# A change to a kernel

A Trainium2 kernel in raw Bass. Each change is traced through the code before it is run; then its result is given, and at the end why.

## The kernel

This version passes the check below. Parts that the changes do not touch are left out, as marked.

~~~python
import concourse.bass as bass
import numpy as np
from concourse import mybir
from contextlib import ExitStack
F32 = mybir.dt.float32
F16 = mybir.dt.float16
I32 = mybir.dt.int32
U32 = mybir.dt.uint32
ALU = mybir.AluOpType
ACT = mybir.ActivationFunctionType
AX = mybir.AxisListType
P = 128
T = 1024
NT = T // P
D = 256
DC = D // P
HALF = 512
# ... lines 18 to 23 left out
CAP = int(np.ceil(1.25 * T / E0))
SLOTS = E0 * CAP
ST = SLOTS // P
ROUTE_SCALE = 2.5
IS = 256
# ... lines 29 to 31 left out
HID = 704
# ... lines 33 to 41 left out
        self.engine, self.done, self.count = engine, done, 0
# ... lines 43 to 53 left out
    env.update(ident=ident, ident16=ident16)
    done = env["sem"]("ident_done")
    with nc.Block() as block:
        @block.gpsimd
        def _(pool):
            chain = Chain(pool, done)
            for m in (ident, ident16):
                chain(pool.memset(m[:, :], 0.0))
                chain(pool.affine_select(out=m[:, :], in_=m[:, :], compare_op=ALU.not_equal, fill=1.0,
                                         base=0, pattern=[[-1, P]], channel_multiplier=1))
# ... lines 64 to 69 left out
def mixture_masks(nc, env, sb):
# ... lines 71 to 74 left out
    env.update(ones16=ones16, upper16=upper16, steps=steps, slot_expert=slot_expert)
    done = env["sem"]("masks_done")
    def fill(pool):
# ... lines 78 to 83 left out
        band(pool, chain, slot_expert[:, :, :], 0, [[P, ST], [-CAP, E0]], 1, CAP)
# ... lines 85 to 88 left out
    env.update(spread=spread, gather_h=gather_h)
    done = env["sem"]("head_masks_done")
# ... lines 91 to 95 left out
def layer_norm(nc, env, tag, x, xn, xnT, interleaved=False, loads=None, side=None, stats=None,
               squares=None):
    sem, ident, psum = env["sem"], env["ident"], env["psum"]
    with ExitStack() as local:
        if stats is None:
            raw = local.enter_context(nc.sbuf_tensor(tag + "_stats", [P, NT, 6], F32))
            mv = local.enter_context(nc.sbuf_tensor(tag + "_mv", [P, NT, 2], F32))
# ... lines 103 to 109 left out
        with nc.Block() as block:
# ... lines 111 to 115 left out
            def _(dve):
                if stats is None:
                    for n in range(NT):
                        if n % X_TILES == 0:
                            dve.wait_ge(env["x_loaded"][n // X_TILES], 16)
                        dve.bn_stats(raw[:, n, :], x[:, n, :]).then_inc(stats_done, 1)
                    for n in range(NT):
                        dve.wait_ge(stats_done, n + 1)
                        dve.bn_aggr(mv[:, n, :], raw[:, n, :]).then_inc(mv_done, 1)
                    dve.wait_ge(mv_done, NT)
                dve.tensor_scalar(var[:, :], mv[:, :, 1], LN_EPS, None, ALU.add).then_inc(var_ready, 1)
                dve.wait_ge(std_ready, 1)
                dve.reciprocal(inv[:, :], std[:, :]).then_inc(inv_done, 1)
                dve.wait_ge(inv_done, 1)
                for n in range(NT):
                    dve.tensor_scalar(xn[:, n, :], x[:, n, :], mv[:, n, 0:1], inv[:, n:n + 1],
                                      ALU.subtract, ALU.mult).then_inc(xn_ready, 1)
            @block.scalar
            def _(act):
                act.wait_ge(var_ready, 1)
                act.activation(std[:, :], var[:, :], ACT.Sqrt).then_inc(std_ready, 1)
                for n in range(NT):
                    act.wait_ge(xT_ready, n + 1)
                    act.activation(xnT[:, :, n * P:(n + 1) * P],
                                   psum[:, n % 2, 0:D].rearrange("p (c t) -> p c t", c=DC),
                                   ACT.Copy).then_inc(evac_done, 1)
                    if squares:
                        act.wait_ge(xn_ready, n + 1)
                        squares(act, n)
            @block.tensor
            def _(pe):
                for n in range(NT):
                    pe.wait_ge(xn_ready, n + 1)
                    if n >= 2:
                        pe.wait_ge(evac_done, n - 1)
                    for c in range(DC):
                        channels = xn[:, n, c::DC] if interleaved else xn[:, n, c * P:(c + 1) * P]
                        last = pe.transpose(psum[:, n % 2, c * P:(c + 1) * P], channels, ident[:, :])
                    last.then_inc(xT_ready, 1)
# ... lines 155 to 163 left out
def route0(nc, env, router_w, e_bias):
    sem, psum, ident = env["sem"], env["psum"], env["ident"]
    xnT, ones16, upper16, steps = env["xnT"], env["ones16"], env["upper16"], env["steps"]
    member, wk_h, wk_l, xn_h, xn_l = (env[k] for k in ("member", "wk_h", "wk_l", "xn_h", "xn_l"))
    xg_h, xg_l, w_slot, slot_expert = env["xg_h"], env["xg_l"], env["w_slot"], env["slot_expert"]
    with ExitStack() as local:
# ... lines 170 to 180 left out
        wmask = tmp("wmask", [P, ST, E0])
        IC = IS // P
        w3T = env["shared_wT"]
        w3 = [tmp(f"w{i}", [P, 2, D]) for i in range(3)]
        sg, up = env["shared_silu"], env["shared_up"]
# ... lines 186 to 199 left out
        turned = psum[:, 7, 0:DC * E0].rearrange("p (c e) -> p c e", c=DC)
        ws = psum[:, 6, 0:ST * E0].rearrange("p (s e) -> p s e", s=ST)
# ... lines 202 to 207 left out
        with nc.Block() as block:
            @block.sync
            def _(sp):
                for e in range(EB):
                    load_expert(sp, env, e, e)
                for b in range(2):
                    sp.wait_ge(w_ready, b + 1)
                    load_expert(sp, env, EB + b, b)
                sp.wait_ge(xn_split, 1)
                for n in range(NT):
                    sp.wait_ge(member_ready, n + 1)
                    sp.dma_start_transpose(env["turned"][n], member[:, n, :, :].rearrange("p e c -> p (e c)"))\
                      .then_inc(env["members_turned"], 16)
                for b in range(2, EB):
                    sp.wait_ge(w_ready, b + 1)
                    load_expert(sp, env, EB + b, b)
            @block.tensor
            def _(pe):
                pe.wait_ge(loaded[0], 16)
                for c in range(DC):
                    last = pe.transpose(turned[:, c, :], rw[:, c * P:(c + 1) * P], ident[0:E0, 0:E0])
# ... lines 229 to 243 left out
                def shared_gate_up(step):
                    t, ic = step // IC, step % IC
                    if step >= 2:
                        pe.wait_ge(up_done, step - 1)
                    for j in range(2):
                        for c in range(DC):
                            last = pe.matmul(psum[:, 2 * (step % 2) + j, :], w3T[j][:, c, ic * P:(ic + 1) * P],
                                             xnT[:, c, t * HALF:(t + 1) * HALF], start=(c == 0), stop=(c == DC - 1))
                    last.then_inc(gu_ready, 1)
                for step in range(2 * IC - 1):
                    shared_gate_up(step)
# ... lines 255 to 260 left out
                shared_gate_up(2 * IC - 1)
                pe.wait_ge(up_done, 2 * IC - 1)
                pe.wait_ge(xn_split, 1)
                for n in range(NT):
                    pe.wait_ge(member_ready, n + 1)
                    for c, k, bank in pieces:
                        if n == 0 and bank == 2:
                            pe.wait_ge(up_done, 2 * IC)
# ... lines 269 to 276 left out
                for s in range(ST):
# ... lines 278 to 283 left out
            def _(act):
                act.wait_ge(rwT_ready, 1)
                act.activation(rwT[:, :, :], turned, ACT.Copy).then_inc(rwT_done, 1)
                act.wait_ge(logits_ready, 1)
                act.activation(prob[:, :, :], logits, ACT.Sigmoid).then_inc(prob_ready, 1)
                for i in range(3):
                    act.wait_ge(wT_ready, i + 1)
                    act.activation(w3T[i][:, :, :], psum[:, i, :].rearrange("p (c x) -> p c x", c=2),
                                   ACT.Copy).then_inc(wT_done, 1)
                def weights_high(e):
                    act.wait_ge(env["expert_loaded"][e], 48)
                    act.activation(w_h[e][:, :, :], wf[e][:, :, :], ACT.Copy, scale=WSCALE).then_inc(w_high, 1)
                    act.wait_ge(w_high, 2 * e + 1)
                    act.activation(wf[e][:, :, :], wf[e][:, :, :], ACT.Copy, scale=WSCALE).then_inc(w_high, 1)
                for step in range(2 * IC):
                    act.wait_ge(gu_ready, step + 1)
                    bank = 2 * (step % 2)
                    act.activation(sg[step], psum[:, bank, :], ACT.Silu)
                    act.activation(up[step], psum[:, bank + 1, :], ACT.Copy).then_inc(up_done, 1)
                    weights_high(step)
                for e in range(2 * IC, EB):
                    weights_high(e)
                for i, (c, k, bank) in enumerate(pieces):
                    at, size = cuts[k]
                    act.wait_ge(gathered, i + 1)
                    act.activation(xg_h[:, c, at:at + size], psum[:, bank, 0:size], ACT.Copy).then_inc(xg_done, 1)
            @block.gpsimd
            def _(pool):
                def weights_low(e):
                    pool.wait_ge(w_high, 2 * e + 2)
                    pool.tensor_tensor(w_l[e][:, :, :], wf[e][:, :, :], w_h[e][:, :, :], ALU.subtract).then_inc(w_ready, 1)
                xn = env["xn"]
                pool.tensor_copy(xn_h[:, :, :], xn[:, :, :]).then_inc(high_done, 1)
                pool.wait_ge(high_done, 1)
                pool.tensor_tensor(xn_l[:, :, :], xn[:, :, :], xn_h[:, :, :], ALU.subtract).then_inc(xn_split, 1)
                pool.wait_ge(dve_done, MAXIMA)
                weights_low(0)
                pool.wait_ge(dve_done, REPLACED)
                weights_low(1)
                pool.wait_ge(member_ready, NT)
                for e in range(2, EB):
                    weights_low(e)
            @block.vector
            def _(dve):
# ... lines 328 to 330 left out
                chain(dve.tensor_tensor(sc[:, :, :], prob[:, :, :], bcast(bias[:, :], 1, NT), ALU.add))
# ... lines 332 to 334 left out
                chain(dve.tensor_tensor(sums[:, :, :], hi2[:, :, :], lo2[:, :, :], ALU.add))
                chain(dve.tensor_tensor(lo2[:, :, 0], hi2[:, :, 0], hi2[:, :, 1], ALU.add))
# ... lines 337 to 344 left out
                chain(dve.tensor_scalar(es[:, :, 0:E0], es[:, :, 0:E0], 0.0, None, ALU.add))
# ... lines 346 to 349 left out
                chain(dve.tensor_scalar(wsum[:, :], wsum[:, :], 1e-20, None, ALU.add))
# ... lines 351 to 354 left out
                chain(dve.scalar_tensor_tensor(keep[:, :, :], pos, float(CAP), sel[:, :, :], ALU.is_lt, ALU.mult))
                chain(dve.scalar_tensor_tensor(place[:, :, :], pos, 1.0, keep[:, :, :], ALU.add, ALU.mult))
# ... lines 357 to 359 left out
                for n in range(NT):
                    dve.tensor_tensor(member[:, n, :, :], bcast(place[:, n, :], 2, CAP),
# ... lines 362 to 366 left out
                dve.wait_ge(ws_ready, 1)
                dve.tensor_tensor(wmask[:, :, :], ws, slot_expert[:, :, :], ALU.mult).then_inc(wm_done, 1)
                dve.wait_ge(wm_done, 1)
                dve.reduce_sum(w_slot[:, :], wmask[:, :, :], AX.X).then_inc(wm_done, 1)
EB = 8
def load_expert(sp, env, e, b):
    w_gate, w_up, w_down = env["expert_weights"]
    wf, loaded = env["wf"][b], env["expert_loaded"][b]
    for j, src in enumerate((w_gate, w_up)):
        sp.dma_start(wf[:, DC * j:DC * (j + 1), :].rearrange("p c i -> p (c i)"),
                     src[bass.ds(e, 1), :, :].rearrange("o (p c) i -> p (o c i)", p=P)).then_inc(loaded, 16)
    sp.dma_start(wf[:, 2 * DC:, :].rearrange("p c d -> p (c d)"),
                 w_down[bass.ds(e, 1), :, :].rearrange("o i d -> (o i) d")).then_inc(loaded, 16)
def experts0(nc, env):
    sem, psum, xg_h, xg_l, yT, wf, loaded = (env[k] for k in ("sem", "psum", "xg_h", "xg_l", "yT", "wf", "expert_loaded"))
    w_h, w_l, w_ready = (env[k] for k in ("w_h", "w_l", "w_ready"))
    with ExitStack() as local:
        def tmp(name, shape, dt=F32):
            return local.enter_context(nc.sbuf_tensor("e0_" + name, shape, dt))
        BANKS = 4
        sg, hf = ([tmp(f"{n}{b}", [P, CAP]) for b in range(BANKS)] for n in ("sg", "hf"))
# ... lines 388 to 393 stand in the diff
                    e = at - late
                    if 0 <= e < (E0 - EB if prepares else E0):
                        do(e // EB, e % EB)
        with nc.Block() as block:
            @block.sync
            def _(sp):
                for e in range(2 * EB, E0):
                    sp.wait_ge(w_ready, e - EB + 1)
                    load_expert(sp, env, e, e % EB)
            @block.tensor
            def _(pe):
                def gate_up(i, b):
                    pe.wait_ge(w_ready, EB * i + b + 1)
                    slots = bass.ds((EB * i + b) * CAP, CAP)
                    for j in range(2):
                        out = psum[:, b % BANKS, j * CAP:(j + 1) * CAP]
                        for c in range(DC):
                            wh, wl = w_h[b][:, DC * j + c, :], w_l[b][:, DC * j + c, :]
                            pe.matmul(out, wh, xg_h[:, c, slots], start=(c == 0), stop=False)
                            pe.matmul(out, wh, xg_l[:, c, slots], start=False, stop=False)
                            last = pe.matmul(out, wl, xg_h[:, c, slots], start=False, stop=(c == DC - 1))
# ... lines 415 to 429 stand in the diff
                    act.wait_ge(gu_ready, EB * i + b + 1)
                    act.activation(sg[b % BANKS][:, :], psum[:, b % BANKS, 0:CAP], ACT.Silu,
                                   scale=1.0 / WSCALE).then_inc(silu_done, 1)
                def hidden_high(i, b):
                    act.wait_ge(h_ready, EB * i + b + 1)
                    act.activation(h_h[b % BANKS][:, :], hf[b % BANKS][:, :], ACT.Copy).then_inc(hh_ready, 1)
                def next_high(i, b):
# ... lines 437 to 443 stand in the diff
                    dve.wait_ge(silu_done, EB * i + b + 1)
                    dve.scalar_tensor_tensor(hf[b % BANKS][:, :], psum[:, b % BANKS, CAP:2 * CAP], 1.0 / WSCALE,
                                             sg[b % BANKS][:, :], ALU.mult, ALU.mult).then_inc(h_ready, 1)
                def hidden_low(i, b):
                    dve.wait_ge(hh_ready, EB * i + b + 1)
                    dve.tensor_tensor(h_l[b % BANKS][:, :], hf[b % BANKS][:, :], h_h[b % BANKS][:, :],
                                      ALU.subtract).then_inc(hl_ready, 1)
# ... lines 451 to 457 stand in the diff
                    dve.scalar_tensor_tensor(w_l[b][:, :, :], wf[b][:, :, :], WSCALE, w_h[b][:, :, :],
                                             ALU.mult, ALU.subtract).then_inc(w_ready, 1)
# ... lines 460 to 483 stand in the diff
                env["head_weights"].split_first(pool)
            @block.tensor
            def _(pe):
                def turn_rows(s):
                    if s >= 2:
                        pe.wait_ge(yl_done, s - 1)
                    for c in range(DC):
                        last = pe.transpose(psum[:, s % 2, c * P:(c + 1) * P], yT[:, c, s * P:(s + 1) * P], ident[:, :])
                    last.then_inc(y_ready, 1)
# ... lines 493 to 504 stand in the diff
                for s in range(ST):
                    if s + 2 < ST:
                        turn_rows(s + 2)
# ... lines 508 to 521 stand in the diff
                    act.wait_ge(o_done, n + 1)
                    act.activation(gate0[:, n, :], gate0[:, n, :], ACT.Silu)
            @block.vector
            def _(dve):
                for s in range(ST):
                    dve.wait_ge(y_ready, s + 1)
                    dve.tensor_scalar(yw_h[:, s, :], psum[:, s % 2, 0:D], w_slot[:, s:s + 1], None,
                                      ALU.mult).then_inc(yh_done, 1)
                    dve.wait_ge(yh_done, s + 1)
                    dve.scalar_tensor_tensor(yw_l[:, s, :], psum[:, s % 2, 0:D], w_slot[:, s:s + 1], yw_h[:, s, :],
# ... lines 532 to 538 stand in the diff
        def tmp(name, shape, dt=F32):
            return local.enter_context(nc.sbuf_tensor(name, shape, dt))
        env["fill_masks"] = mixture_masks(nc, env, tmp)
        env["member"] = tmp("member", [P, NT, E0, CAP], F16)
        env["wk_h"], env["wk_l"] = tmp("wk_h", [P, NT, E0], F16), tmp("wk_l", [P, NT, E0], F16)
        env["yT"] = tmp("yT", [P, DC, SLOTS])
        env["w_slot"] = tmp("w_slot", [P, ST])
        env["shared_weights"] = [w["L0_ffn_shared_" + k] for k in ("gate", "up", "down")]
        env["shared_wT"] = [tmp(f"shared_wT{i}", [P, 2, D]) for i in range(3)]
        env["shared_hT"] = tmp("shared_hT", [P, IS // P, T])
        xn_h, xn_l = tmp("xn_h", [P, NT, D], F16), tmp("xn_l", [P, NT, D], F16)
        env["xn_h"], env["xn_l"] = xn_h, xn_l
        with ExitStack() as experts:
            def part(name, shape, dt=F32):
                return experts.enter_context(nc.sbuf_tensor(name, shape, dt))
            env["xg_h"], env["xg_l"] = part("xg_h", [P, DC, SLOTS], F16), part("xg_l", [P, DC, SLOTS], F16)
            env["wf"] = [part(f"wf{b}", [P, 3 * DC, P]) for b in range(EB)]
            env["w_h"], env["w_l"] = ([part(f"w{x}{b}", [P, 3 * DC, P], F16) for b in range(EB)] for x in "hl")
            env["members_turned"] = env["sem"]("members_turned")
            env["w_high"], env["w_ready"] = env["sem"]("e0_wh"), env["sem"]("e0_w")
            env["expert_loaded"] = [env["sem"](f"expert_loaded{b}") for b in range(EB)]
            env["expert_weights"] = [w["L0_ffn_" + k] for k in ("W_gate", "W_up", "W_down")]
            silu = nc.alloc_sbuf_tensor_at("r0_sg", [P, 2 * IS // P, HALF], F32, offset=203 * 1024)
            env["shared_silu"] = [silu[:, step, :] for step in range(2 * IS // P)]
            env["shared_up"] = [half[:, c, :].bitcast(F32) for half in (env["xT_h"], env["xT_l"]) for c in range(DC)]
            late = nc.alloc_sbuf_tensor_at("c0_turned", [P, NT - IN_XN, ST, P], F16, offset=211 * 1024)
            rows = env["xn"][:, :, :].rearrange("p n d -> p (n d)").bitcast(F16)
            env["turned"] = [rows[:, n * SLOTS:(n + 1) * SLOTS].rearrange("p (s t) -> p s t", t=P) for n in range(IN_XN)] \
# ... lines 567 to 572 left out
        sem = env["sem"]
# ... lines 574 to 609 left out
        sem = env["sem"]
# ... lines 611 to 670 left out
def attention0(nc, env, w):
    sem, psum, ident = env["sem"], env["psum"], env["ident"]
# ... lines 673 to 680 left out
    VB, PB = 3, 3
# ... lines 682 to 721 left out
    with ExitStack() as local:
# ... lines 723 to 738 left out
        pT = [tmp(f"pT{g}", [P, KT, 2, HALF], F16) for g in range(2)]
# ... lines 740 to 742 left out
        turned = [sem(f"a0_tu{b}") for b in range(PB)]
        (scale_ready, made, high_done, low_done, ss_ready, var_ready, pow_ready, r_ready, qkn_ready, s_ready, max_ready,
         exp_ready, part_ready, share_ready, p_high, p_low, pv_ready, o_high, o_low) = (
            sem("a0_" + s) for s in (
                "sc", "mu", "hi", "lo", "ss", "vr", "pw", "rr", "qn", "s", "mx", "ex", "pa", "sh", "ph", "pl", "pv", "oh", "ol"))
# ... lines 748 to 758 left out
        def tile_high(act, t, m):
            i = QT * t + m
            act.wait_ge(share_ready, i + 1)
            if i >= PB:
                act.wait_ge(turned[i % PB], 16 * (i // PB))
            act.activation(halves[i % PB][:, :, 0, :], ex[m % 2][:, :].rearrange("p (k q) -> p k q", q=P), ACT.Copy,
# ... lines 765 to 770 left out
        def turn_tile(sp, t, m):
# ... lines 772 to 775 left out
            sp.dma_start_transpose(pT[g][:, :, :, cols].rearrange("p k a q -> p (k a) q"),
                                   halves[i % PB][:, :, :, :].rearrange("p k a q -> p (k a q)")).then_inc(turned[i % PB], 16)
        def wait_turned(engine, t, g):
            for i in range(QT * t + 4 * g, QT * t + 4 * g + 4):
                engine.wait_ge(turned[i % PB], 16 * (i // PB + 1))
        def high_outputs(act, t, g):
            act.wait_ge(pv_ready, 2 * t + g + 1)
            act.activation(oT_h[:, t, g * HALF:(g + 1) * HALF], psum[:, O_BANKS[g], :], ACT.Copy, scale=1.0 / PROB).then_inc(o_high, 1)
        def low_outputs(dve, t, g):
            dve.wait_ge(o_high, 2 * t + g + 1)
            low, high = (x[:, t, g * HALF:(g + 1) * HALF] for x in (oT_l, oT_h))
# ... lines 787 to 794 left out
        with nc.Block() as block:
            @block.sync
            def _(sp):
                def load(h):
                    sp.wait_ge(w_ready, h - 1)
                    weights.load(sp, h, h % 2)
                for i, name in enumerate(("L0_attn_q_scale", "L0_attn_k_scale")):
                    sp.dma_start(scales[:, i:i + 1], w[name].rearrange("(p a) -> p a", a=1)).then_inc(scale_loaded[i], 16)
                load(2)
                for k in range(2):
                    later.load(sp, k)
                for t in range(H):
                    turn_tile(sp, t, 0)
                    if t + 3 < H:
                        load(t + 3)
                    turn_tile(sp, t, 1)
                    if t > 0:
                        later.store(sp, t - 1)
                    if 0 < t < later.CHUNKS - 1:
                        later.load(sp, t + 1)
                    turn_tile(sp, t, 2)
                    if t == H - 1:
                        sp.wait_ge(ss_ready, 2 * H)
                        sp.wait_ge(made, unit_count(H - 2, ("side", 1, NS - 1)))
                        later.wait_stored(sp, later.WO_CHUNKS)
                        for part, dst in enumerate(env["wo_halves"]):
                            sp.dma_start(dst.rearrange("p h e -> p (h e)"), env["split_rest"][:, part, 0:H * D])\
                              .then_inc(wo_loaded, 16)
                    for m in range(3, QT):
                        turn_tile(sp, t, m)
                sp.wait_ge(wo_loaded, 32)
# ... lines 826 to 856 left out
            def _(pe):
# ... lines 858 to 872 left out
                def side(t, unit, r):
# ... lines 874 to 885 left out
                    else:
# ... lines 887 to 891 left out
                        for k in range(tiles):
                            n = g * tiles + k
                            dst = out[:, k * cols:(k + 1) * cols]
                            for c in range(DC):
                                xh, xl = (x[:, c, n * P:(n + 1) * P] for x in (xT_h, xT_l))
# ... lines 897 to 901 left out
                def scores(t, m, b, turned):
                    if m == 0:
                        pe.wait_ge(low_done, turned)
# ... lines 905 to 950 left out
            def _(act):
                def side(t, unit, r):
# ... lines 953 to 958 left out
                    if kind == "qk":
# ... lines 960 to 963 left out
                        act.activation(qk[:, two, :, :].rearrange("p n j d -> p (n j d)"), bank, ACT.Copy).then_inc(high_done, 1)
                    elif kind == "turn":
# ... lines 966 to 969 left out
                        act.activation(qkT_h[b][:, j, cols], bank, ACT.Copy, scale=qk_scale[:, j:j + 1]).then_inc(high_done, 1)
# ... lines 971 to 1002 left out
            def _(dve):
                def squares(u, half, copied):
# ... lines 1005 to 1011 left out
                    dve.tensor_scalar(ss[:, cols], ss[:, cols], 1.0 / HD, RMS_EPS0 * WSCALE * WSCALE, ALU.mult,
                                      ALU.add).then_inc(var_ready, 1)
# ... lines 1014 to 1034 left out
                def shares(t, m):
                    dve.wait_ge(exp_ready, QT * t + m + 1)
                    dve.tensor_scalar(part[:, m:m + 1], total[:, m:m + 1], 1.0 / PROB, 0.0, ALU.mult, ALU.add).then_inc(part_ready, 1)
# ... lines 1038 to 1070 left out
class Router1:
    def __init__(self, nc, env, w, keep):
        sem, self.psum = env["sem"], env["psum"]
# ... lines 1074 to 1124 left out
        for out, pattern, base, step in ((self.main_place, [[P, E1]], OVER * P + 1, 0), (self.experts, [[1, E1]], 0, 0), (self.rank, [[0, 1]], 0, 1),
                                         (self.reach, [[0, 1]], P - 1 - SLOTS1, P)):
# ... lines 1127 to 1160 left out
    def find_slots(self, dve):
# ... lines 1162 to 1170 left out
        dve.tensor_scalar(self.slot[:, :, :], self.best_key[:, :, 0:K1], -1.0, None, ALU.add).then_inc(self.slot_ready, 1)
    def find_windows(self, dve):
        chain, some = self.chain, slice(0, OVER)
        start1 = self.start1[some, :]
        extra, extra_upto, before, mine, part = (
            x[:, :] for x in (self.extra, self.extra_upto, self.extra_before, self.mine, self.part))
# ... lines 1177 to 1183 left out
        extra_upto, before = self.extra_upto[some, :], self.extra_before[some, :]
# ... lines 1185 to 1189 left out
        dve.tensor_scalar(self.extra_offset[:, :], self.found[:, 0:1], float(SLOTS1), None, ALU.add).then_inc(self.table_ready, 1)
# ... lines 1191 to 1193 left out
        dve.tensor_scalar(self.main_offset[:, :], self.start1[0:1, :], -1.0, None, ALU.add).then_inc(self.table_ready, 1)
# ... lines 1195 to 1228 left out
class Shared1:
    QUARTERS = SH1 // P
    def __init__(self, nc, env, w, keep):
        sem = env["sem"]
        self.psum, self.xT_h, self.xT_l = env["psum"], env["xT_h"], env["xT_l"]
# ... lines 1234 to 1236 left out
        (self.gu_ready, self.silu_done, self.up_done, self.h_ready, self.hh_ready, self.hl_ready, self.y_ready, self.y_done) = (
            sem("s1_" + s) for s in ("gu", "si", "up", "h", "hh", "hl", "y", "yd"))
# ... lines 1239 to 1243 left out
    def gate_up(self, pe, k):
# ... lines 1245 to 1258 left out
    def silu(self, act, k):
# ... lines 1260 to 1264 left out
        act.activation(self.up[half][:, :], self.psum[:, 5, :], ACT.Copy, scale=1.0 / WSCALE).then_inc(self.up_done, 1)
    def hidden(self, pool, k):
        pool.wait_ge(self.silu_done, k + 1)
        pool.wait_ge(self.up_done, k + 1)
        pool.tensor_tensor(self.up[k % 2][:, :], self.sg[k % 2][:, :], self.up[k % 2][:, :], ALU.mult).then_inc(self.h_ready, 1)
    def high(self, act, k):
        act.wait_ge(self.h_ready, k + 1)
        act.activation(self.h_h[k][:, :], self.up[k % 2][:, :], ACT.Copy).then_inc(self.hh_ready, 1)
# ... lines 1273 to 1277 left out
    def down(self, pe, n):
        pe.wait_ge(self.hl_ready, 2 * self.QUARTERS)
        if n >= 4:
            pe.wait_ge(self.y_done, n - 3)
# ... lines 1282 to 1289 left out
        last.then_inc(self.y_ready, 1)
    def down_done(self, act, n, out):
        act.wait_ge(self.y_ready, n + 1)
        act.activation(out[:, n, :], self.down_slot(n), ACT.Copy, scale=1.0 / WSCALE).then_inc(self.y_done, 1)
class Blocks1:
# ... lines 1295 to 1298 left out
        self.psum, self.table, self.xTs = env["psum"], router.table, xTs
        self.gu_src, self.dn_src = [w["L1_ffn_" + k] for k in ("wg", "wu")], w["L1_ffn_wd"]
        self.y_dram = nc.dram_tensor("block_outputs", [WINDOWS * P, D], F32, kind="Internal").ap()
        sem = env["sem"]
# ... lines 1303 to 1308 left out
        self.laid, self.gu_ready, self.silu_ready, self.h_ready, self.y_ready, self.y_done = (
            sem("e1_" + s) for s in ("la", "gu", "si", "h", "y", "yd"))
# ... lines 1311 to 1327 left out
    def load(self, sp, q):
# ... lines 1329 to 1332 left out
        if q >= self.DOWN:
            sp.wait_ge(self.y_ready, q - self.DOWN + 1)
# ... lines 1335 to 1365 left out
    def gate_up(self, pe, q):
        b, out, at = q % self.LAID, self.gate_bank(q), self.at[q]
        pe.wait_ge(self.laid, 2 * (q + 1))
        if q >= 2:
            pe.wait_ge(self.h_ready, q - 1)
# ... lines 1371 to 1375 left out
    def down(self, pe, q):
        b, k = q % self.DOWN, q % self.HIDDEN
        pe.wait_ge(self.dn_loaded[b], self.loads(q, self.DOWN, 1))
        pe.wait_ge(self.h_ready, q + 1)
        if q:
            pe.wait_ge(self.y_done, q)
# ... lines 1382 to 1384 left out
        last.then_inc(self.y_ready, 1)
    def silu(self, act, q):
        k = q % self.HIDDEN
        act.wait_ge(self.gu_ready, q + 1)
        if q >= self.HIDDEN:
            act.wait_ge(self.h_ready, q - self.HIDDEN + 1)
        act.activation(self.sg[k][F1:2 * F1, :], self.gate_bank(q)[0:F1, 0:2 * P], ACT.Silu).then_inc(self.silu_ready, 1)
    def outputs(self, act, q):
        i, kind = q // 3, q % 3
        b, stored = i % 2, (self.extra_stored if kind == 2 else self.main_stored)
        act.wait_ge(self.y_ready, q + 1)
# ... lines 1396 to 1398 left out
        act.activation(dst, self.psum[:, 2:4, 0:D], ACT.Copy).then_inc(self.y_done, 1)
    def store(self, act, q):
        i, kind = q // 3, q % 3
        b = i % 2
        act.wait_ge(self.y_done, q + 1)
# ... lines 1404 to 1411 left out
    def hidden(self, dve, q):
        k = q % self.HIDDEN
        dve.wait_ge(self.silu_ready, q + 1)
        if q >= self.HIDDEN:
            dve.wait_ge(self.y_ready, q - self.HIDDEN + 1)
# ... lines 1417 to 1420 left out
        last.then_inc(self.h_ready, 1)
def gated_linear_attention(nc, env, w, out):
    sem, psum, ident, ident16, x = env["sem"], env["psum"], env["ident"], env["ident16"], env["x"]
# ... lines 1424 to 1487 left out
    (y_ready, gated_ready, x_ready, stats_done, mv_done, var_ready, std_ready, inv_done, xn_ready, ms_done, rt_done, inv2_done, xr_ready,
     t_ready, xnT_done, xT_high, xT_done, xT_low) = (
        sem("p1_" + s) for s in ("y", "gt", "x", "st", "mv", "va", "sd", "iv", "xn", "ms", "rt", "i2", "xr", "t", "et", "eh", "ex", "el"))
    oT_h, oT_l, gate0, mv = env["oT_h"], env["oT_l"], env["gate0"], env["x1_stats"]
# ... lines 1492 to 1514 left out
    with nc.Block() as block:
        @block.sync
        def _(sp):
            split_stored(sp)
            for i, name in enumerate(("L1_attn_ln1_w", "L1_attn_ln2_w")):
                sp.dma_start(ln[:, i, :], w[name].rearrange("(c p) -> p c", p=P), allow_slow_non_contiguous=True).then_inc(ln_loaded[i], 16)
            for i, (dst, src) in enumerate(loads):
                sp.dma_start(dst[:, :, :], src.rearrange("(c p) n -> p c n", p=P)).then_inc(w_loaded[i], 16)
            router.load(sp)
            sp.dma_start(wg2[:, :], w["L1_attn_Wkg2"]).then_inc(w_loaded[5], 16)
            sp.dma_start(bg2[:, :], w["L1_attn_bkg2"].rearrange("(p a) -> p a", a=1)).then_inc(w_loaded[6], 16)
            sp.dma_start(bg[:, :], w["L1_attn_bg"].rearrange("(a n) -> a n", a=1)).then_inc(w_loaded[7], 16)
            sp.wait_ge(y_ready, NT)
            shared.load(sp)
            router.store_table(sp)
            sp.wait_ge(xs_stored, 16 * NT * K1)
            sp.wait_ge(g_ready, NT // 2)
            for i in range(ROW_BUFFERS):
                load_rows(sp, i)
            sp.wait_ge(o_step, STEPS // 2)
            sp.wait_ge(router.table_loaded, 16)
            for q in range(blocks.RAW):
                blocks.load(sp, q)
        @block.gpsimd
        def _(pool):
            split_stored(pool)
            router.masks(pool)
            fill_head_masks(pool)
            pool.wait_ge(w_loaded[3], 16)
            for c in range(DC):
                pool.tensor_copy(wv_dh[:, c, :].rearrange("p (c d h) -> p c d h", c=2, d=8),
                                 wv[:, c, :].rearrange("p (h c d) -> p c d h", c=2, d=8)).then_inc(wv_ready, 1)
            pool.wait_ge(xn_ready, NT)
            pool.wait_ge(router.slot_ready, 1)
            for i in range(NT * K1):
                scatter(pool, i)
        @block.tensor
        def _(pe):
            def project(n):
# ... lines 1554 to 1563 left out
                last.then_inc(y_ready, 1)
# ... lines 1565 to 1686 left out
        def _(act):
# ... lines 1688 to 1690 left out
            def turned(n):
# ... lines 1692 to 1694 left out
                if n == 0:
                    act.wait_ge(y_ready, 1)
                act.activation(env["xT_h"][:, :, cols], src, ACT.Copy).then_inc(xT_high, 1)
                act.activation(xnT[:, :, cols], src, ACT.Copy).then_inc(xnT_done, 1)
# ... lines 1699 to 1704 left out
            def middle_out(half):
                act.wait_ge(mid_ready, half + 1)
                act.activation(mid[:, half * HALF:(half + 1) * HALF], psum[0:G1, half, :], ACT.Copy).then_inc(mid_done, 1)
# ... lines 1708 to 1733 left out
            act.activation(qT[:, :], two(2), ACT.Copy).then_inc(qk_done, 1)
# ... lines 1735 to 1740 left out
            act.activation(kT[:, :], two(4), ACT.Copy, scale=float(GV) ** -0.5).then_inc(qk_done, 1)
            act.wait_ge(v_ready, 1)
            act.activation(v_h[:, 0, :], two(2), ACT.Copy).then_inc(vh_done, 1)
# ... lines 1744 to 1747 left out
            act.activation(v_h[:, 1, :], two(6), ACT.Copy).then_inc(vh_done, 1)
# ... lines 1749 to 1752 left out
            for cv in range(2):
                act.wait_ge(o_step, 8 * (cv + 1))
                act.activation(oT[:, cv, :], two(4 + 2 * cv), ACT.Copy).then_inc(oT_done, 1)
        @block.vector
        def _(dve):
# ... lines 1758 to 1763 left out
            def gate(n):
                dve.wait_ge(y_ready, n + 1)
# ... lines 1766 to 1769 left out
            def add_up(n):
                dve.wait_ge(gated_ready, n + 1)
                dve.tensor_tensor(x[:, n, :], x[:, n, :], gated[n % 2][:, :], ALU.add).then_inc(x_ready, 1)
            def variance(n):
# ... lines 1774 to 1778 left out
                dve.tensor_scalar(ln_var[:, n:n + 1], mv[:, n, 1:2], LN_EPS, None, ALU.add).then_inc(var_ready, 1)
# ... lines 1780 to 1786 left out
            def mean_square(n):
                one = slice(n, n + 1)
                dve.wait_ge(squares_done[0], n + 1)
                dve.tensor_scalar(ms[:, one], ms[:, one], 1.0 / D, RMS_EPS1, ALU.mult, ALU.add).then_inc(ms_done, 1)
# ... lines 1791 to 1822 left out
            for s in range(STEPS):
# ... lines 1824 to 1834 left out
                dve.tensor_tensor_scan(state[s % 2][:, :], dec[:, :], kv[s % 2][:, :], 0.0, ALU.mult, ALU.add).then_inc(st_ready, 1)
# ... lines 1836 to 1845 left out
    t3_ready, o_done = sem("g3_t"), sem("g3_o")
    big = ogT[:, :, :].rearrange("p c t -> p (c t)").rearrange("p (h d) -> p h d", d=GV)
    dve_done, sq_done, rt_done, og_ready, t_ready, evac, y_ready, s_done = (
# ... lines 1849 to 1871 left out
    with nc.Block() as block:
        @block.vector
        def _(dve):
            chain = Chain(dve, dve_done)
            def turned(i):
# ... lines 1877 to 1879 left out
            def add_residual(n):
                dve.wait_ge(y_ready, n + 1)
                dve.tensor_tensor(s1[:, n, :], side_bank(n), xn[:, n, :], ALU.add).then_inc(s_done, 1)
# ... lines 1883 to 1890 left out
            def head_norm(step, half):
                tiles, heads = slice(half * NT // 2, (half + 1) * NT // 2), slice(half * NT * GH // 2, (half + 1) * NT * GH // 2)
                part, squares = oh[:, heads, :], big[:, heads, :]
                if step == 0:
                    dve.wait_ge(o_done, NT // 2 * (half + 1))
# ... lines 1896 to 1911 left out
            def side(q):
# ... lines 1913 to 1926 left out
                if q == TURN2 - 4:
                    dve.wait_ge(squares_done[1], NT)
                    dve.tensor_scalar(ms[:, :], ms[:, :], 1.0 / D, RMS_EPS1, ALU.mult, ALU.add).then_inc(ms2_done, 1)
# ... lines 1930 to 1943 left out
        def _(sp):
            sp.wait_ge(router.table_loaded, 16)
            for i in range(ROW_BUFFERS, ROW_BLOCKS):
                sp.wait_ge(rows_turned, i - ROW_BUFFERS + 1)
                load_rows(sp, i)
            for q in range(blocks.RAW, PAIRS):
                blocks.load(sp, q)
                if q == WO_AT:
                    sp.dma_start(wo[:, :, :], w["L1_attn_Wo"].rearrange("(c p) n -> p c n", p=P)).then_inc(wo_loaded, 16)
        @block.gpsimd
        def _(pool):
            pool.memset(xTs[:, :, SLOTS1:], 0.0).then_inc(tail_done, 1)
            for q in range(PAIRS):
                blocks.lay(pool, q)
                k, behind = (q - 6) // GATE_EVERY, (q - 6) % GATE_EVERY
                if 0 <= k < SHARED_HALVES and behind == 0:
                    shared.hidden(pool, k)
                if 1 <= k <= SHARED_HALVES and behind == 0:
                    shared.low(pool, k - 1)
        @block.scalar
        def _(act):
            def out_turned(n):
                act.wait_ge(t3_ready, n + 1)
                act.activation(o[:, n, :].rearrange("p (h c d) -> p c d h", c=2, d=8),
                               psum[:, 4 + n % 2, 0:D].rearrange("p (c d h) -> p c d h", c=2, d=8), ACT.Copy).then_inc(o_done, 1)
            def turned(i):
# ... lines 1970 to 1972 left out
            def gated_turned(n):
                act.wait_ge(t_ready, n + 1)
                act.activation(ogT[:, :, tokens_of(n)], spare(n).rearrange("p (c t) -> p c t", c=DC),
                               ACT.Copy).then_inc(evac, 1)
# ... lines 1977 to 2016 left out
            for q in range(PAIRS):
# ... lines 2018 to 2023 left out
                if q == MLP_AT[0]:
                    act.wait_ge(y_ready, NT)
# ... lines 2026 to 2033 left out
        def _(pe):
            def turn_state(n):
                if n >= 2:
                    pe.wait_ge(o_done, n - 1)
# ... lines 2038 to 2056 left out
            def product(n):
# ... lines 2058 to 2065 left out
                last.then_inc(y_ready, 1)
            def turn_normed(n):
                pe.wait_ge(x2r_ready, n + 1)
                if n < 4:
                    pe.wait_ge(shared.y_done, n + 5)
# ... lines 2071 to 2075 left out
            def side(q):
                if q % GATE_EVERY == 0 and q // GATE_EVERY < SHARED_HALVES:
                    if q == 0:
                        pe.wait_ge(o_done, NT)
# ... lines 2080 to 2121 left out
    gu_ready, silu_done, h_ready, hh_ready, hl_ready, y_ready, y_done = (
        sem("m1_" + s) for s in ("gu", "si", "h", "hh", "hl", "y", "yd"))
    with nc.Block() as block:
        steps = [(f, half) for f in range(FT) for half in range(2)]
        @block.sync
        def _(sp):
            tokens = out.rearrange("(n p) d -> p n d", p=P)
            for at in range(0, NT, OUT_TILES):
                sp.wait_ge(x_ready, at + OUT_TILES)
                sp.dma_start(tokens[:, at:at + OUT_TILES, :], x[:, at:at + OUT_TILES, :]).then_inc(out_stored[at // OUT_TILES], 16)
            for done in out_stored:
                sp.wait_ge(done, 16)
        @block.gpsimd
        def _(pool):
            blocks.wait_stored(pool)
            for i in range(NT * K1):
                two, behind = i // 2, i - 2 * len(steps) - 2
                if i % 2 == 0 and 1 <= two <= len(steps):
                    pool.wait_ge(gu_ready, two)
                elif behind >= 0 and behind % 3 == 0:
                    pool.wait_ge(y_ready, behind // 3 + 1)
                gather(pool, i)
        @block.tensor
        def _(pe):
            def weights_of(part):
                whole, up, down = mlp[:, part, :], DC * HID, 2 * DC * HID
# ... lines 2148 to 2151 left out
            for s, (f, half) in enumerate(steps):
                rows = min(P, HID - f * P)
                if s >= 2:
                    pe.wait_ge(h_ready, s - 1)
# ... lines 2156 to 2164 left out
            for n in range(NT):
                if n == NT // 2:
                    pe.wait_ge(hl_ready, len(steps))
                if n >= 4:
                    pe.wait_ge(y_done, n - 3)
# ... lines 2170 to 2176 left out
                last.then_inc(y_ready, 1)
        @block.scalar
        def _(act):
            def silu(s, rows):
                act.wait_ge(gu_ready, s + 1)
                if s >= 2:
                    act.wait_ge(h_ready, s - 1)
                act.activation(sg[0:rows, s % 2, :], psum[0:rows, 2 * (s % 2), :], ACT.Silu,
                               scale=1.0 / WSCALE).then_inc(silu_done, 1)
            for s, (f, half) in enumerate(steps):
                rows = min(P, HID - f * P)
                silu(s, rows)
                act.wait_ge(h_ready, s + 1)
                act.activation(hT_h[0:rows, f, half * HALF:(half + 1) * HALF], hf[0:rows, s % 2, :],
                               ACT.Copy).then_inc(hh_ready, 1)
            for n in range(NT):
                act.wait_ge(mixed, K1 * (n + 1))
                act.activation(mix[:, n, :], mix[:, n, :], ACT.Silu).then_inc(gate_ready, 1)
        @block.vector
        def _(dve):
            TAKES = (4, 6, 8, 10, 11)
            def take(n):
                dve.wait_ge(gathered[n], 16 * K1)
                for k in range(K1):
                    if k:
                        dve.wait_ge(mixed, K1 * n + k)
                    dve.scalar_tensor_tensor(mix[:, n, :], yg[:, n, k, :], share[:, n, k:k + 1], mix[:, n, :],
                                             ALU.mult, ALU.add).then_inc(mixed, 1)
            for s, (f, half) in enumerate(steps):
# ... lines 2206 to 2209 left out
                dve.scalar_tensor_tensor(hf[0:rows, s % 2, :], psum[0:rows, 2 * (s % 2) + 1, :], 1.0 / WSCALE,
                                         sg[0:rows, s % 2, :], ALU.mult, ALU.mult).then_inc(h_ready, 1)
# ... lines 2212 to 2216 left out
            def product(n):
                dve.wait_ge(gate_ready, n + 1)
                dve.wait_ge(y_done, n + 1)
# ... lines 2220 to 2222 left out
            def add(n):
                dve.wait_ge(p_ready, n + 1)
                dve.tensor_tensor(x[:, n, :], x[:, n, :], prod[n % 2][:, :], ALU.add).then_inc(x_ready, 1)
            for n in range(NT):
                if n + len(TAKES) < NT:
                    take(n + len(TAKES))
                dve.wait_ge(y_ready, n + 1)
                dve.scalar_tensor_tensor(s1[:, n, :], psum[:, 4 + n % 4, 0:D], 1.0 / WSCALE, s1[:, n, :],
                                         ALU.mult, ALU.add).then_inc(y_done, 1)
# ... lines 2232 to 2243 left out
        def sem(name):
            in_use.append(nc.alloc_semaphore(name=name))
            return in_use[-1]
        env = {"sem": sem, "sb": sb}
        env["psum"] = ctx.enter_context(nc.psum_tensor("psum", [P, 8, HALF], F32))
# ... lines 2249 to 2253 left out
            def _(sp):
                tokens = w["L0_attn_x"][0].rearrange("(n p) d -> p n d", p=P)
                for i, loaded in enumerate(x_loaded):
                    tiles = slice(i * X_TILES, (i + 1) * X_TILES)
                    sp.dma_start(x[:, tiles, :], tokens[:, tiles, :]).then_inc(loaded, 16)
# ... lines 2259 to 2298 left out
~~~

## The check

Each version is built for the chip and then run in the instruction-level simulator with its race detector on. The run must end, and the outputs must be finite and agree with the reference within bounds. A version can fail by a data race, a semaphore race, a deadlock, NaN or inf, wrong values, a read of memory that it has not written, or a refusal by the build. The simulator fills memory that was never written with NaN and refuses most reads of bytes that still belong to an earlier tile. The race detector takes semaphore waits and drains, with what follows from them, as order. Queue order serves between TensorE's matmuls and transposes, except in the row-tile case below; on another engine it does not order a compute instruction's write after an earlier compute instruction's read, whatever the distance. It also counts as data races, when nothing orders them, two engines on one PSUM bank and 32-partition quadrant, reads included; two matmuls from different row tiles of one tiling mode into one bank and quadrant; and two Pool instructions in which different Q7 cores both read or both write the same 16 partitions, the cores being counted from each operand's start partition. A wait on an engine's compute instruction covers its earlier compute instructions. Most reads of SBUF or PSUM bytes last written under another tensor's name are refused, padding included.

## Change 1, to the kernel above

~~~diff
--- before.py
+++ after.py
@@ -388,6 +388,15 @@
         h_h, h_l = ([tmp(f"{n}{b}", [P, CAP], F16) for b in range(BANKS)] for n in ("hh", "hl"))
         wh_ready, gu_ready, silu_done, h_ready, hh_ready, hl_ready, y_ready, y_done = (
             sem("e0_" + s) for s in ("nwh", "gu", "si", "h", "hh", "hl", "y", "yd"))
+        shared_h, shared_ready, shared_done = (sem("e0_" + s) for s in ("sh", "sr", "sd"))
+        gate0, hT, w3T = (env[k] for k in ("gate0", "shared_hT", "shared_wT"))
+        IC, SHARED_FROM = IS // P, 8
+        OUTS, SHARED_BANK = 3, 7
+        def out_place(e):
+            return psum[:, BANKS + e % OUTS, 0:DC * CAP]
+        def shared_tile(e):
+            n, odd = divmod(e - SHARED_FROM, 2)
+            return n if e >= SHARED_FROM and not odd and n < NT else None
         def rounds(*jobs):
             for at in range(E0 + max(late for late, _, _ in jobs)):
                 for late, do, prepares in jobs:
@@ -415,15 +424,29 @@
                     last.then_inc(gu_ready, 1)
                 def down(i, b):
                     pe.wait_ge(hl_ready, EB * i + b + 1)
+                    if EB * i + b >= OUTS:
+                        pe.wait_ge(y_done, EB * i + b - OUTS + 1)
                     hh, hl = h_h[b % BANKS][:, :], h_l[b % BANKS][:, :]
                     for c in range(DC):
-                        out = psum[:, BANKS + b % BANKS, c * CAP:(c + 1) * CAP]
+                        out = out_place(EB * i + b)[:, c * CAP:(c + 1) * CAP]
                         wh, wl = w_h[b][:, 2 * DC + c, :], w_l[b][:, 2 * DC + c, :]
                         pe.matmul(out, wh, hh, start=True, stop=False)
                         pe.matmul(out, wh, hl, start=False, stop=False)
                         last = pe.matmul(out, wl, hh, start=False, stop=True)
                     last.then_inc(y_ready, 1)
-                rounds((3, down, False), (0, gate_up, False))
+                def shared_down(i, b):
+                    n = shared_tile(EB * i + b)
+                    if n is None:
+                        return
+                    if n == 0:
+                        pe.wait_ge(shared_h, 2 * IC)
+                    if n:
+                        pe.wait_ge(shared_done, n)
+                    for ic in range(IC):
+                        last = pe.matmul(psum[:, SHARED_BANK, 0:D], hT[:, ic, n * P:(n + 1) * P], w3T[2][:, ic, :],
+                                         start=(ic == 0), stop=(ic == IC - 1))
+                    last.then_inc(shared_ready, 1)
+                rounds((3, down, False), (0, gate_up, False), (0, shared_down, False))
             @block.scalar
             def _(act):
                 def silu(i, b):
@@ -437,7 +460,19 @@
                     act.wait_ge(y_ready, EB * i + b + 1)
                     act.wait_ge(loaded[b], 48 * i + 96)
                     act.activation(w_h[b][:, :, :], wf[b][:, :, :], ACT.Copy, scale=WSCALE).then_inc(wh_ready, 1)
-                rounds((0, silu, False), (3, next_high, True), (0, hidden_high, False))
+                def shared_copy(i, b):
+                    n = shared_tile(EB * i + b)
+                    if n is None:
+                        return
+                    act.wait_ge(shared_ready, n + 1)
+                    act.activation(gate0[:, n, :], psum[:, SHARED_BANK, 0:D], ACT.Copy).then_inc(shared_done, 1)
+                rounds((0, silu, False), (3, next_high, True), (0, hidden_high, False), (1, shared_copy, False))
+            @block.gpsimd
+            def _(pool):
+                for step in range(2 * IC):
+                    t, ic = step // IC, step % IC
+                    pool.tensor_tensor(hT[:, ic, t * HALF:(t + 1) * HALF], env["shared_up"][step], env["shared_silu"][step],
+                                       ALU.mult).then_inc(shared_h, 1)
             @block.vector
             def _(dve):
                 def hidden(i, b):
@@ -451,7 +486,7 @@
                 def outputs(i, b):
                     dve.wait_ge(y_ready, EB * i + b + 1)
                     dve.tensor_scalar(yT[:, :, bass.ds((EB * i + b) * CAP, CAP)],
-                                      psum[:, BANKS + b % BANKS, 0:DC * CAP].rearrange("p (c s) -> p c s", c=DC),
+                                      out_place(EB * i + b).rearrange("p (c s) -> p c s", c=DC),
                                       1.0 / WSCALE, None, ALU.mult).then_inc(y_done, 1)
                 def next_low(i, b):
                     dve.wait_ge(wh_ready, EB * i + b + 1)
@@ -460,24 +495,18 @@
                 rounds((0, hidden, False), (3, next_low, True), (0, hidden_low, False), (3, outputs, False))
 def combine0(nc, env):
     sem, psum, ident = (env[k] for k in ("sem", "psum", "ident"))
-    turned, yT, w_slot, gate0, hT, w3T = (env[k] for k in ("turned", "yT", "w_slot", "gate0", "shared_hT", "shared_wT"))
-    IC = IS // P
+    turned, yT, w_slot, gate0 = (env[k] for k in ("turned", "yT", "w_slot", "gate0"))
     with ExitStack() as local:
         def tmp(name, shape, dt=F32):
             return local.enter_context(nc.sbuf_tensor("c0_" + name, shape, dt))
         yw_h, yw_l = tmp("yw_h", [P, ST, D], F16), tmp("yw_l", [P, ST, D], F16)
-        y_ready, yh_done, yl_done, o_ready, o_done, x_high, h_ready = (
-            sem("c1_" + s) for s in ("y", "yh", "yl", "o", "od", "xh", "h"))
+        y_ready, yh_done, yl_done, o_ready, o_done, x_high = (
+            sem("c1_" + s) for s in ("y", "yh", "yl", "o", "od", "xh"))
         with nc.Block() as block:
             block.sync(env["head_weights"].load_first)
             @block.gpsimd
             def _(pool):
-                for step in range(2 * IC):
-                    t, ic = step // IC, step % IC
-                    pool.tensor_tensor(hT[:, ic, t * HALF:(t + 1) * HALF], env["shared_up"][step], env["shared_silu"][step],
-                                       ALU.mult).then_inc(h_ready, 1)
                 high, low, whole = env["xT_h"], env["xT_l"], env["xnT"]
-                pool.wait_ge(h_ready, 2 * IC)
                 pool.tensor_copy(high[:, :, :], whole[:, :, :]).then_inc(x_high, 1)
                 pool.wait_ge(x_high, 1)
                 pool.tensor_tensor(low[:, :, :], whole[:, :, :], high[:, :, :], ALU.subtract)
@@ -493,12 +522,9 @@
                 def summed(n, s):
                     out = psum[:, 4 + n % 2, 0:D]
                     pe.matmul(out, turned[n][:, s, :], yw_h[:, s, :], start=(s == 0), stop=False)
-                    pe.matmul(out, turned[n][:, s, :], yw_l[:, s, :], start=False, stop=False)
-                def shared_down(n):
-                    for ic in range(IC):
-                        last = pe.matmul(psum[:, 4 + n % 2, 0:D], hT[:, ic, n * P:(n + 1) * P], w3T[2][:, ic, :],
-                                         start=False, stop=(ic == IC - 1))
-                    last.then_inc(o_ready, 1)
+                    last = pe.matmul(out, turned[n][:, s, :], yw_l[:, s, :], start=False, stop=(s == ST - 1))
+                    if s == ST - 1:
+                        last.then_inc(o_ready, 1)
                 turn_rows(0)
                 turn_rows(1)
                 pe.wait_ge(env["members_turned"], 16 * NT)
@@ -508,14 +534,10 @@
                     pe.wait_ge(yl_done, s + 1)
                     for n in range(2):
                         summed(n, s)
-                pe.wait_ge(h_ready, 2 * IC)
-                shared_down(0)
-                shared_down(1)
                 for n in range(2, NT):
                     pe.wait_ge(o_done, n - 1)
                     for s in range(ST):
                         summed(n, s)
-                    shared_down(n)
             @block.scalar
             def _(act):
                 for n in range(NT):
@@ -532,7 +554,7 @@
                                              ALU.mult, ALU.subtract).then_inc(yl_done, 1)
                 for n in range(NT):
                     dve.wait_ge(o_ready, n + 1)
-                    dve.tensor_copy(gate0[:, n, :], psum[:, 4 + n % 2, 0:D]).then_inc(o_done, 1)
+                    dve.tensor_tensor(gate0[:, n, :], psum[:, 4 + n % 2, 0:D], gate0[:, n, :], ALU.add).then_inc(o_done, 1)
 IN_XN = 3
 def mixture0(nc, env, w):
     with ExitStack() as local:
~~~

### Trace

1. The hunks in order.
   - Setup of `experts0`: semaphores `shared_h`, `shared_ready`, `shared_done`; lookups of `gate0`, `shared_hT`, `shared_wT`; `out_place(e)` on banks 4 to 6; `SHARED_BANK` 7; `shared_tile`.
   - PE: `down` gains a `y_done` wait and moves to `out_place`; a new job `shared_down` runs at lateness 0.
   - ACT: a new job `shared_copy` at lateness 1 writes `gate0`.
   - Pool: the hT products move here from `combine0`.
   - DVE: `outputs` reads `out_place`.
   - `combine0`: the Pool products, `h_ready` and PE `shared_down` go; `o_ready` moves to the last `summed` matmul; DVE adds PSUM to `gate0`.

2. Does three-bank rotation let `down` overwrite a bank not yet read? `out_place(e)` is bank 4 + e % 3, so e = 0, 1, 2, 3 give banks 4, 5, 6, 4. `down` for e = 3 waits `y_done` >= 3 - 3 + 1 = 1, so outputs(0) has completed. For e = 11 (i = 1, b = 3) the bank is 6 and the wait is for 9, so outputs 0 to 8 are done, and 8 also used bank 6. The last expert E0 - 1 waits for E0 - 3, covering E0 - 4. The reader uses the same `out_place(EB * i + b)`, after `y_ready` >= e + 1. The index is global on both sides, so the wrap at b = 7 to 0 causes no mismatch. One engine increments `y_done`. The rotation is ordered.

3. Can the new wait close a cycle? PE at trip `at` runs down(at - 3), gate_up(at), shared_down(at). DVE runs hidden(at), next_low(at - 3), hidden_low(at), outputs(at - 3). down(e) sits in PE trip e + 3 and needs outputs(e - 3), in DVE trip e. That trip needs silu(e), from gate_up(e) in PE trip e, and `y_ready` for e - 3, also PE trip e. next_low(e - 3) needs ACT next_high(e - 3) in ACT trip e, whose inputs are `y_ready` from PE trip e and loads. Every dependency is at least three PE trips older, so no cycle.

4. When does `shared_tile` fire? e = 8, 10, ..., 22 give n = 0, 1, ..., 7; odd offsets give None, and e = 24 gives n = 8, rejected by n < NT. The value of E0 is left out. The loop `range(2 * EB, E0)` and `IN_XN` times SLOTS fitting xn fit a larger E0, such as 32 with CAP 40; E0 of at least 23 is needed for all eight tiles. With 32, DC*CAP = 80 fp32 columns, well inside a bank of 512, as is D = 256.

5. Can `shared_down` and `shared_copy` wait on each other for ever? shared_down(0) is in PE trip 8 and waits `shared_h` >= 4; IC = 2, so Pool makes 4 increments without any wait. shared_down(n) in PE trip 8 + 2n waits `shared_done` >= n. Copy n - 1 is in ACT trip 8 + 2(n - 1) + 1 = 7 + 2n, one trip earlier. For n = 1 the copy is in ACT trip 9, after silu(9), next_high(6) and hidden_high(9), all fed by PE trip 9 or before, while PE waits in trip 10. For n = 7 the wait is for 7 in trip 22, and copy 6 is in ACT trip 21. The eighth copy is in ACT trip 23. Conversely, shared_copy(e) waits for PE trip e, already passed once silu(e + 1) ran. The pair advances.

6. Bank 7: does another user share it? `down` now touches banks 4 to 6 and `gate_up` banks 0 to 3. PE writes bank 7, ACT reads it after `shared_ready` >= n + 1, and the next write waits `shared_done` >= n. The first write follows `route0`, across a Block end. Whether that end orders engines: `combine0` has PE transpose `yT` written by DVE with only `s >= 2` guarded, so the printed code rests on it and is consistent with it. The group opens at ic = 0 with `start` and closes at ic = 1, alone in its bank, as the Trainium skill's PSUM page requires for accumulation bits.

7. Operands of the moved products. Pool reads `shared_up` (F32 views of xT_h and xT_l, 1024 F16 per chunk = 512 F32) and `shared_silu` (at 203 KiB, 8 KiB long), both written by ACT in `route0`; it writes hT in SBUF. No PSUM operand, and all start at partition 0, so each core keeps its partitions. The late `turned` area starts at 211 KiB, just past the silu area's end. hT is allocated in the mixture's outer scope, and w3T[2] was filled in `route0`.

8. The removed `pool.wait_ge(h_ready, 2 * IC)` guarded xT_h, whose bytes hold `shared_up`, against the later copy. Is that write after read still ordered? PE in `experts0` waits `shared_h` >= 4 before tile 0, and the Block ends before `combine0` writes `high`. All four reads are complete, so the wait is not missed. `low` also follows `x_high`.

9. `gate0` is now written during `experts0`. Does it exist and is it free then? Its allocation is in left-out lines. It is used in `gated_linear_attention`, so it outlives the mixture's stack. It cannot overlap `turned`, since `combine0` writes it while later tiles of `turned` are still read. Overlap with expert buffers cannot be excluded from the printed lines; nothing shows it.

10. `combine0` sums: for n = 0 and 1 the s loop interleaves banks 4 and 5, so the groups lie in different banks. At s = ST - 1 both matmuls carry `stop` and increment, n = 0 first, so `o_ready` reaches 1 then 2. n = 2 waits `o_done` >= 1 and reuses bank 4; n = 7 waits 6, bank 5. DVE waits n + 1 and runs `tensor_tensor` with one PSUM input and one SBUF input; the skill's PSUM page forbids only two PSUM inputs. The in-place output names the same elements. `gate0[:, n, :]` was written by ACT in the earlier Block. The ACT Silu follows `o_done` >= n + 1.

11. Values: each tile gets routed sum plus shared product, as before, with unscaled w3T and no double addition. Names: e0_sh, e0_sr, e0_sd differ from the printed e0 names. No new SBUF tensor is allocated.

12. Weighing: rotation, trip order, bank 7 and the moved products all close. The riskiest new access is the early write of `gate0` with its bank 7 reuse; the bank closes by `pe.wait_ge(shared_done, n)`, and the buffer's lifetime rests on its later use. The forecast is a pass, with the unseen allocation of `gate0` as the remaining doubt.

Verdict before the run: it passes the check (chance of passing: 84 in 100).

### Result

The version passed the check. It also gave the right result on a Trainium2 chip.

## Why change 1 passed

A near version failed with a data race:

~~~text
PsumBankConflict: PSUM bank conflict (core 0): DVE READ(psum) and the earlier PE WRITE(psum) both use PSUM bank 4, partitions 0-31, and nothing orders them: the earlier instruction is PE instruction #414 and engine DVE is only synchronized with PE instructions through #408.
Prior Instruction I-1062 :  PE Matmult out=[dt.float32@psum_set+2168:[[4096, 128], [1, 40]]] in=[dt.float16@e0_hh1_set:[[40, 128], [1, 40]], dt.float16@wl1_set+640:[[768, 128], [1, 128]]] start_tensor_calc=False stop_tensor_calc=True tile_size=(128, 128) tile_position=(0, 0)  update:S[e0_y]++1
[cut]
~~~

From that version to this one (the hunks that bear on the fault; 2 others are left out):

~~~diff
--- before.py
+++ after.py
@@ -392,9 +392,7 @@
         gate0, hT, w3T = (env[k] for k in ("gate0", "shared_hT", "shared_wT"))
         IC, SHARED_FROM = IS // P, 8
-        def out_place(b):
-            k = b % BANKS
-            return psum[:, BANKS + k // 2, (k % 2) * DC * CAP:(k % 2 + 1) * DC * CAP]
-        def shared_bank(n):
-            return psum[:, BANKS + 2 + n % 2, 0:D]
+        OUTS, SHARED_BANK = 3, 7
+        def out_place(e):
+            return psum[:, BANKS + e % OUTS, 0:DC * CAP]
         def shared_tile(e):
             n, odd = divmod(e - SHARED_FROM, 2)
@@ -427,7 +425,9 @@
                 def down(i, b):
                     pe.wait_ge(hl_ready, EB * i + b + 1)
+                    if EB * i + b >= OUTS:
+                        pe.wait_ge(y_done, EB * i + b - OUTS + 1)
                     hh, hl = h_h[b % BANKS][:, :], h_l[b % BANKS][:, :]
                     for c in range(DC):
-                        out = out_place(b)[:, c * CAP:(c + 1) * CAP]
+                        out = out_place(EB * i + b)[:, c * CAP:(c + 1) * CAP]
                         wh, wl = w_h[b][:, 2 * DC + c, :], w_l[b][:, 2 * DC + c, :]
                         pe.matmul(out, wh, hh, start=True, stop=False)
@@ -487,5 +487,5 @@
                     dve.wait_ge(y_ready, EB * i + b + 1)
                     dve.tensor_scalar(yT[:, :, bass.ds((EB * i + b) * CAP, CAP)],
-                                      out_place(b).rearrange("p (c s) -> p c s", c=DC),
+                                      out_place(EB * i + b).rearrange("p (c s) -> p c s", c=DC),
                                       1.0 / WSCALE, None, ALU.mult).then_inc(y_done, 1)
                 def next_low(i, b):
~~~

The easiest place to break was PSUM sharing between `down` on PE and `outputs` on DVE. In the near version `k = b % BANKS` with `BANKS + k // 2` put experts b = 0 and 1 in bank 4. The message's write at psum+2168 is 4·512 + 120: bank 4, column 80 + 40, the c = 1 half of b = 1, with inputs `e0_hh1` and `wl1`. DVE was synchronized only through PE #408, not #414. The DVE read is likely `outputs` of a b = 0 expert. Disjoint columns do not help: the check counts two engines on one bank and 32-partition quadrant as a race, and the Trainium skill's PSUM page calls this a collision.

Here `psum[:, BANKS + e % OUTS, 0:DC * CAP]` gives neighbours separate banks 4, 5, 6. Reuse comes three experts later, and `pe.wait_ge(y_done, EB * i + b - OUTS + 1)` orders it. That wait is needed: `hidden_low(e)` precedes `outputs(e - 3)` in DVE's trip, so `hl_ready` does not cover that read. The old kernel's four banks were covered by `hl_ready`, since `outputs(e - 4)` ends a trip before `hidden_low(e)`. Three banks without the wait were not run. Bank 7 is separate, guarded by `pe.wait_ge(shared_done, n)`.

The trace in hindsight. Step 2 decided it: banks 4, 5, 6, 4 for e = 0 to 3, and a wait of 9 at e = 11, recount correctly. Step 3's absence of a cycle and step 5's trips 10, 21, 22 and 23 also hold. Step 2 did not say why `hl_ready` is too weak for three banks. Step 9's "cannot overlap `turned`" is shown only for tiles read after the write of `gate0[:, n, :]`; the pass settles this and the doubt about expert buffers for the simulator. Steps 4, 7 and 9 rested partly on left-out lines. The message's 40-column output supports CAP = 40, hence E0 = 32, as step 4 guessed.

To carry over. When output slots in PSUM are repacked to free a bank, check that consecutive slots which PE writes and DVE reads lie in different banks, and recount whether the existing wait still covers the read at the shorter reuse distance.
